# A change to a kernel

A Trainium2 kernel in raw Bass. Each change is traced through the code before it is run; then its result is given, and at the end why.

## The inputs

From the reference program:

~~~python
kernel_name = 'mk_decoder_postln_d1_seqx_r2_1c31dc'
~~~

The reference program's inputs, by name, type and shape:

~~~text
x: float32 [8, 512, 512]
ctx_1024: float32 [8, 512, 512]
L0_attn_qn_w: float32 [512]
L0_attn_qn_b: float32 [512]
L0_attn_q_w: float32 [512, 512]
L0_attn_q_b: float32 [512]
L0_attn_kvn_w: float32 [512]
L0_attn_kvn_b: float32 [512]
L0_attn_kv_w: float32 [512, 1024]
L0_attn_kv_b: float32 [1024]
L0_attn_out_w: float32 [512, 512]
L0_attn_out_b: float32 [512]
L0_attn_ln_w: float32 [32]
L0_attn_ln_b: float32 [32]
L0_attn_rh_w: float32 [512, 1]
L0_attn_rh_b: float32 [1]
L0_xattn_Wq: float32 [512, 512]
L0_xattn_Wk: float32 [512, 512]
L0_xattn_Wv: float32 [512, 512]
L0_ffn_cn_w1: float32 [512, 512]
L0_ffn_cn_b1: float32 [512]
L0_ffn_cn_w2: float32 [512, 256]
L0_ffn_cn_b2: float32 [256]
L0_ffn_cn_w3: float32 [256, 128]
L0_ffn_cn_b3: float32 [128]
L0_ffn_cn_w4: float32 [128, 1]
L0_ffn_cn_b4: float32 [1]
L0_ffn_gc_w1: float32 [512, 256]
L0_ffn_gc_b1: float32 [256]
L0_ffn_gc_w2: float32 [256, 128]
L0_ffn_gc_b2: float32 [128]
L0_ffn_gc_w3: float32 [128, 1]
L0_ffn_gc_b3: float32 [1]
L0_ffn_adaptive_range: float32 [1]
~~~

## The kernel

This version passes the check below. Parts that the changes do not touch are left out, as marked.

~~~python
from contextlib import ExitStack
import numpy as np
import concourse.bass as bass
from concourse import mybir
F32 = mybir.dt.float32
F32R = mybir.dt.float32r
ACT = mybir.ActivationFunctionType
ALU = mybir.AluOpType
AX_X = mybir.AxisListType.X
P = 128
B, S, D = 8, 512, 512
T = S // P
K = D // P
H, HD = 16, 32
G = 4
HG = H // G
GQ = HG * HD
# ... lines 18 to 32 stand in the diff
ROW = 3 * HD
def counts(value):
    return not isinstance(value, int) or value > 0
# ... lines 36 to 39 left out
def rows(dram, b):
    return dram[bass.ds(b, 1)].rearrange("o (t p) d -> p (o t) d", p=P)
# ... lines 42 to 53 left out
def within(done, i):
    return range(done[i - 1] if i else 0, done[i])
ROOM_W, ROOM_Z, ROOM_STACK = 48 * 1024, 48 * 1024, 32 * 1024
class Retention:
    def __init__(self, nc, ctx):
        def sem(name):
            return ctx.enter_context(nc.semaphore("r_" + name))
        with ExitStack() as room:
            def sb(name, shape, dt=F32):
                return room.enter_context(nc.sbuf_tensor("r_" + name, shape, dt))
            self.part = sb("part", [P, 2, 4, S])
            self.xn = sb("xn", [P, 2, T, D])
            self.cn = sb("cn", [P, T, D])
# ... lines 67 to 72 left out
            self.w_hi = sb("w_hi", [P, 3, K, D], F32R)
            self.w_lo = sb("w_lo", [P, 3, K, D], F32R)
# ... lines 75 to 81 left out
    def split_part(self, m, half):
        if m < 2:
            at = slice(half * D // 2, (half + 1) * D // 2)
            return self.raw[m][:, :, half:D:2], self.w_hi[:, m, :, at], self.w_lo[:, m, :, at]
        at = slice(half * K // 2, (half + 1) * K // 2)
        return self.raw[m][:, at, :], self.w_hi[:, m, at, :], self.w_lo[:, m, at, :]
SPLITS = ((0, 0), (0, 1), (2, 0), (2, 1), (1, 0), (1, 1))
SPLIT_AT, OUT_PART_AT, R_STATS_AT, R_NORM_AT = (3, 5, 8, 10), 3, 2, 9
def attention_phase(nc, x, x1, w, ctx_in, w_next, ret):
    ctx = ExitStack()
    with ctx:
        def sb(name, shape, dt=F32):
            return ctx.enter_context(nc.sbuf_tensor("a_" + name, shape, dt))
        def sem(name):
            return ctx.enter_context(nc.semaphore("a_" + name))
        w_hi = sb("w_hi", [P, K, G, 3 * GQ], F32R)
        w_lo = sb("w_lo", [P, K, G, 3 * GQ], F32R)
        zT_hi = sb("zT_hi", [P, K, S], F32R)
        zT_lo = sb("zT_lo", [P, K, S], F32R)
        z = sb("z", [P, T, D])
        qk = sb("qk", [P, T, 2 * HG, HD])
        turn = sb("turn", [P, 2, T * HG * HD])
# ... lines 104 to 115 stand in the diff
        head_b = sb("head_b", [P, HD])
        norm_wb = sb("norm_wb", [P, 4, K])
        cos = sb("cos", [P, T, HD // 2])
# ... lines 119 to 128 left out
        v = sb("v", [P, G, T, GQ])
        mean = sb("mean", [P, 2, T * HG])
        rstd = sb("rstd", [P, 2, T * HG])
        neg_max = sb("neg_max", [P, T, ROW + HG])
# ... lines 133 to 143 stand in the diff
        raw_out = y[:, :, :]
        def ps(name):
            return ctx.enter_context(nc.psum_tensor("a_" + name, [P, S], F32))
        bank_max = [ps("max0"), ps("max1"), ps("max2")]
        bank_exp = [ps("exp0"), ps("exp1")]
        bank_o = ps("o")
        bank_t = [ps("t0"), ps("t1")]
        bank_last = bank_max + bank_t[1:]
        bank_2 = [bank_o] + bank_exp + bank_t[:1]
# ... lines 153 to 158 left out
        qkv_done, qkv_saved = sem("qkv_done"), sem("qkv_saved")
        turned, mean_done, centred, squared = sem("turned"), sem("mean_done"), sem("centred"), sem("squared")
        var_done, n_done = sem("var_done"), sem("n_done")
        nT_done, nThi_done, nTlo_done = sem("nT_done"), sem("nThi_done"), sem("nTlo_done")
        stacked = [sem("stacked%d" % h) for h in range(HG)]
        score_done, max_done, summed = sem("score_done"), sem("max_done"), sem("summed")
        inverted, inverse_done, inverse_saved = sem("inverted"), sem("inverse_done"), sem("inverse_saved")
        maxrow_done, maxrow_saved, maxrow_spread = sem("maxrow_done"), sem("maxrow_saved"), sem("maxrow_spread")
        keyscore_done, exp_done, pv_done = sem("keyscore_done"), sem("exp_done"), sem("pv_done")
        attn_done, attn_high, attnT_done = sem("attn_done"), sem("attn_high"), sem("attnT_done")
        out_done, y_in, y_biased, y_sum, x1_out = sem("out_done"), sem("y_in"), sem("y_biased"), sem("y_sum"), sem("x1_out")
        dve_step, pool_step = sem("dve_step"), sem("pool_step")
        loads_x = [(rh_w[:, :], w["rh_w"].rearrange("n o -> (n o)").partition_broadcast(P)),
                   (rh_b[:, :], w["rh_b"].partition_broadcast(P)), (norm_wb[:, :, :], w["norm_wb"])]
        loads_w = [(raw_q[:, k], w["q_w"].rearrange("(k p) (g n) -> p k g n", p=P, n=GQ)[:, k]) for k in range(K)]
        loads_w += [(raw_kv[:, k], w["kv_w"].rearrange("(k p) (c g n) -> p k c g n", p=P, c=2, n=GQ)[:, k])
                    for k in range(K)]
        loads = []
        loads += [(qkv_bias[:, :, 0:GQ], w["q_b"].rearrange("(g n) -> g n", g=G).partition_broadcast(P))]
        loads += [(qkv_bias[:, :, (c + 1) * GQ:(c + 2) * GQ],
                   w["kv_b"].rearrange("(c g n) -> c g n", c=2, g=G)[c].partition_broadcast(P)) for c in range(2)]
        loads += [(out_bias[:, :], w["out_b"].partition_broadcast(P))]
        loads += [(head_w[:, :], w["ln_w"].partition_broadcast(P)), (head_b[:, :], w["ln_b"].partition_broadcast(P))]
# ... lines 182 to 187 stand in the diff
                    unit(b, g, 4 if b < B - 1 else G - 1 - g, b + 2 < B)
        @block.sync
        def _(sp):
            def regroup(U, par):
                if counts(U - 1):
                    sp.wait_ge(keyscore_done, T * HG * (U - 1))
                sp.wait_ge(nTlo_done, 2 * U + 2)
                for h in range(HG):
                    src = slice(h * HD, (h + 1) * HD)
                    for j, c, parts in ((h, 0, (nT_hi, nT_lo, nT_hi)), (HG + h, 1, (nT_hi, nT_hi, nT_lo))):
                        for r, part in enumerate(parts):
                            sp.dma_start(stack[r * HD:(r + 1) * HD, par, j, :].bitcast(F32), part[src, c, :].bitcast(F32)).then_inc(stacked[h], 16)
            def regroup_side(U, par, s):
                c = SIDES[s]
                sp.wait_ge(nTlo_done, 2 * U + s + 1)
                for h in range(HG):
                    src = slice(h * HD, (h + 1) * HD)
                    j, parts = ((h, (nT_hi, nT_lo, nT_hi)), (HG + h, (nT_hi, nT_hi, nT_lo)))[c]
# ... lines 206 to 220 stand in the diff
                        sp.wait_ge(out_low, 1)
                    sp.dma_start(y[:, :, :], rows(x, b)).then_inc(y_in, 16)
            sp.dma_start(z[:, :, :], rows(x, 0)).then_inc(x_in, 16)
            for dst, src in loads_x:
                sp.dma_start(dst, src).then_inc(load_x, 16)
            for dst, src in loads_w:
                sp.dma_start(dst, src).then_inc(load_w, 16)
            for dst, src in loads:
                sp.dma_start(dst, src).then_inc(load, 16)
            sp.dma_start(raw_out, w["out_w"].rearrange("(k p) n -> p k n", p=P)).then_inc(load_out, 16)
            sp.wait_ge(zT_done, T)
            sp.dma_start(z[:, :, :], rows(x, 1)).then_inc(x_in, 16)
# ... lines 233 to 236 left out
            sp.wait_ge(qkv_done, T * G * B)
            for m in (0, 2, 1):
                sp.dma_start(ret.raw[m], w_next[("Wk", "Wq", "Wv")[m]].rearrange("(k p) n -> p k n", p=P)).then_inc(ret.load_w, 16)
            sp.dma_start(ret.xn[:, 0], rows(x1, 0)).then_inc(ret.x_in[0], 16)
            sp.dma_start(ret.cn[:, :, :], rows(ctx_in, 0)).then_inc(ret.c_in, 16)
            for t in range(T):
                sp.wait_ge(y_sum, T * (B - 1) + t + 1)
                sp.dma_start(x1[B - 1, t * P:(t + 1) * P, :], y[:, t, :]).then_inc(x1_out, 16)
            sp.wait_ge(x1_out, 16 * (B - 1) + 16 * T)
        @block.gpsimd
        def _(pool):
# ... lines 248 to 258 left out
            def rotate(U, s):
# ... lines 260 to 265 left out
                pool.wait_ge(qkv_saved, T * U + T)
# ... lines 267 to 302 left out
            def unit(b, g, left, more):
                U = G * b + g
                if left >= 2:
# ... lines 306 to 311 left out
                if left >= 3:
# ... lines 313 to 341 left out
        def _(dve):
            steps = Steps()
            dve.wait_ge(const_done, 2)
            for half in range(2):
                for h in range(HG):
                    last = nc.vector.tensor_copy(stack[ROW:ROW + HG, half, HG + h, :],
                                                 ident[ROW:ROW + HG, ROW + h:ROW + h + 1].broadcast_to((HG, S)))
            last.then_inc(split_done, 1)
            dve.wait_ge(split_done, 1)
            def x_stats(b, t):
# ... lines 352 to 358 stand in the diff
                for t in range(T):
                    last = nc.vector.bn_aggr(moments[:, t, :], stats[:, t, :])
# ... lines 361 to 383 left out
            def z_low(b, t):
                at = slice(t * P, (t + 1) * P)
# ... lines 386 to 388 left out
            def save_qkv(U, g, t, bank):
                dve.wait_ge(qkv_done, T * U + t + 1)
                if t == 0:
                    if counts(U):
                        dve.wait_ge(turned, 2 * U)
                nc.vector.tensor_tensor(qk[:, t].rearrange("p h i -> p (h i)"), bank[:, 0:2 * GQ],
                                        qkv_bias[:, g, 0:2 * GQ], ALU.add)
                nc.vector.tensor_tensor(v[:, g, t, :], bank[:, 2 * GQ:3 * GQ],
                                        qkv_bias[:, g, 2 * GQ:3 * GQ], ALU.add).then_inc(qkv_saved, 1)
# ... lines 398 to 414 left out
            def turn_low(U, s, bank):
                c = SIDES[s]
                dve.wait_ge(nThi_done, 2 * U + s + 1)
                nc.vector.tensor_tensor(nT_lo[:, c, :], bank[:, :], nT_hi[:, c, :].bitcast(F32),
                                        ALU.subtract).then_inc(nTlo_done, 1)
            def row_max(U, i):
                h, t = divmod(i, T)
# ... lines 422 to 433 left out
            def invert(U, par):
# ... lines 435 to 439 left out
                nc.vector.tensor_copy(inverses[:, :, :].rearrange("p t (h i) -> p t h i", h=HG),
                                      sums[:, par].unsqueeze(3).broadcast_to((P, T, HG, HD))).then_inc(inverted, 1)
# ... lines 442 to 451 stand in the diff
                dve.wait_ge(out_done, T * b + t + 1)
                nc.vector.tensor_tensor(y[:, t, :], bank[:, :], y[:, t, :],
                                        ALU.add).then_inc(y_sum, 1)
            def next_lower(m, half):
                raw, hi, lo = ret.split_part(m, half)
                dve.wait_ge(ret.w_high, SPLITS.index((m, half)) + 1)
# ... lines 458 to 474 left out
            def unit(b, g, left, more):
                U = G * b + g
                for i in range(T * HG):
                    if left == 0 and i == R_STATS_AT:
                        next_stats()
                    if left == 0 and i == R_NORM_AT:
                        next_norm()
                    if left == 0 and i in SPLIT_AT:
                        next_lower(*SPLITS[SPLIT_AT.index(i)])
# ... lines 484 to 501 stand in the diff
                    if g == 3 and more and i == FINAL_AFTER:
# ... lines 503 to 511 stand in the diff
                        invert(U, g % 2)
                    if i == SAVE_MAX_AT and left >= 1:
# ... lines 514 to 516 left out
            def w_lower(k, c, g0, g1):
                raw = raw_q[:, k, g0:g1] if c == 0 else raw_kv[:, k, c - 1, g0:g1]
                at = slice(c * GQ, (c + 1) * GQ)
                return nc.vector.scalar_tensor_tensor(w_lo[:, k, g0:g1, at], raw, norm_wb[:, min(c, 1), k:k + 1],
                                                      w_hi[:, k, g0:g1, at].bitcast(F32), ALU.mult, ALU.subtract)
            def add_bias_products(g0, g1):
                for c in range(3):
                    at = slice(c * GQ, (c + 1) * GQ)
                    last = nc.vector.tensor_tensor(qkv_bias[:, g0:g1, at], qkv_bias[:, g0:g1, at],
                                                   bank_max[c][:, g0 * GQ:g1 * GQ].rearrange("p (g n) -> p g n", n=GQ), ALU.add)
                last.then_inc(dve_step, 1)
                dve.wait_ge(dve_step, steps.next())
            def rotate(U, s):
# ... lines 530 to 535 left out
                dve.wait_ge(qkv_saved, T * U + T)
# ... lines 537 to 549 left out
                last = nc.vector.bn_stats(stats[:, t, :], z[:, t, :])
            last.then_inc(dve_step, 1)
            dve.wait_ge(dve_step, steps.next())
# ... lines 553 to 559 stand in the diff
                    x_shift(0)
            nc.vector.tensor_copy(scratch[:, 0:1], per_step[:, 0:1]).then_inc(x_read, 1)
            for t in range(2):
# ... lines 563 to 574 left out
            for t in range(T):
                save_qkv(0, 0, t, bank_t[t % 2])
# ... lines 577 to 586 left out
            for t in range(2):
                save_qkv(1, 1, t, bank_t[t % 2])
# ... lines 589 to 591 left out
            nc.vector.tensor_tensor(wo_lo[:, :, :], raw_out, wo_hi[:, :, :].bitcast(F32), ALU.subtract).then_inc(out_low, 1)
            for t in range(2, T):
                save_qkv(1, 1, t, bank_t[t % 2])
            x_stats(1, 3)
            turn_low(0, 0, bank_t[0])
# ... lines 597 to 599 left out
            turn_low(0, 1, bank_t[1])
# ... lines 601 to 603 left out
            for t in range(T):
                save_qkv(2, 2, t, bank_2[t])
            for i in range(T * HG):
                row_max(0, i)
                if i == 3:
                    head_var(1, 1, False)
            spread_max(0, 0)
# ... lines 611 to 617 stand in the diff
            next_lower(*SPLITS[-1])
        @block.scalar
        def _(act):
# ... lines 621 to 626 left out
            def z_high(b, t):
                at = slice(t * P, (t + 1) * P)
# ... lines 629 to 631 left out
                nc.scalar.activation(zT_hi[:, :, at], bank_exp[t % 2][:, :].rearrange("p (k n) -> p k n", k=K),
                                     ACT.Copy).then_inc(zhi_done, 1)
# ... lines 634 to 637 left out
            def turn_high(U, s, bank):
# ... lines 639 to 643 left out
                nc.scalar.activation(nT_hi[:, c, :], bank[:, :], ACT.Copy).then_inc(nThi_done, 1)
            def sum_exps(U, par, i):
                h, t = divmod(i, T)
# ... lines 647 to 650 left out
                                     bias=neg_max[:, t, ROW + h:ROW + h + 1],
                                     accum_out=sums[:, par, t, h:h + 1]).then_inc(summed, 1)
            def save_inverse(U):
# ... lines 654 to 660 stand in the diff
                    nc.scalar.activation(stack[ROW:ROW + HG, par, h, :], bank_max[1][ROW:ROW + HG, :],
                                         ACT.Copy).then_inc(maxrow_saved, 1)
            def exps(U, i):
                kt, h = divmod(i, HG)
                if h == 0 and counts(T * U + kt - 1):
# ... lines 666 to 676 stand in the diff
                nc.scalar.activation(hi, raw, ACT.Copy).then_inc(ret.w_high, 1)
            def unit(b, g, left, more):
                U = G * b + g
                for i in range(T * HG):
                    if left == 0 and i in SPLIT_AT:
                        next_higher(*SPLITS[SPLIT_AT.index(i)])
                    if left >= 1 and i >= 1:
                        for m in within(QS_DONE, i - 1):
                            sum_exps(U + 1, (g + 1) % 2, m)
# ... lines 686 to 698 stand in the diff
                            x_norm(b + 1, t)
                        if g == 0 and left == 4 and i == Z_HIGH_AT[t]:
                            z_high(b + 1, t)
                    if i == SAVE_MAX_AT and left >= 1:
                        save_max(U + 1, (g + 1) % 2)
            def w_higher(k, c, g0, g1):
                raw = raw_q[:, k, g0:g1] if c == 0 else raw_kv[:, k, c - 1, g0:g1]
                return nc.scalar.activation(w_hi[:, k, g0:g1, c * GQ:(c + 1) * GQ], raw, ACT.Copy,
# ... lines 707 to 721 left out
            nc.scalar.activation(wo_hi[:, :, :], raw_out, ACT.Copy).then_inc(out_high, 1)
            for s in range(2):
                turn_high(0, s, bank_t[s])
# ... lines 725 to 728 left out
                sum_exps(0, 0, i)
            save_max(0, 0)
# ... lines 731 to 737 stand in the diff
        def _(pe):
            mm = nc.tensor.matmul
# ... lines 740 to 745 left out
            def project(U, g, t, k, bank):
                at = slice(t * P, (t + 1) * P)
                bank = bank[:, 0:3 * GQ]
                mm(bank, zT_hi[:, k, at], w_hi[:, k, g, :], start=k == 0, stop=False)
                mm(bank, zT_hi[:, k, at], w_lo[:, k, g, :], start=False, stop=False)
                last = mm(bank, zT_lo[:, k, at], w_hi[:, k, g, :], start=False, stop=k == K - 1)
# ... lines 752 to 760 left out
            def query_scores(U, par, i):
                h, t = divmod(i, T)
# ... lines 763 to 770 left out
                mm(bank_max[i % NB][:, :], stack[0:ROW, par, h, t * P:(t + 1) * P], stack[0:ROW, par, HG + h, :],
# ... lines 772 to 778 left out
            def key_scores(U, par, i):
                kt, h = divmod(i, HG)
                if i < 2:
                    pe.wait_ge(maxrow_saved, 2 * U + i + 1)
                elif i == 2:
# ... lines 784 to 786 left out
                mm(bank_exp[i % 2][:, :], stack[0:ROW + HG, par, HG + h, kt * P:(kt + 1) * P],
                   stack[0:ROW + HG, par, h, :], start=True, stop=True).then_inc(keyscore_done, 1)
            def weigh(U, g, kt):
                pe.wait_ge(exp_done, T * HG * U + HG * (kt + 1))
                if kt == 0 and counts(U):
                    pe.wait_ge(attnT_done, U)
                for h in range(HG):
                    at = slice(h * HD, (h + 1) * HD)
                    last = mm(bank_o[at, :], v[:, g, kt, at], probs[:, kt % 2, h, :],
                              start=kt == 0, stop=kt == T - 1, tile_position=(0, h * HD))
                last.then_inc(pv_done, 1)
            def spread_inverse(U):
                pe.wait_ge(inverted, U + 1)
# ... lines 800 to 823 stand in the diff
                    if t < one:
                        if t == 1:
                            pe.wait_ge(nTlo_done, 2 * (U + 1) + 2)
                        elif counts(U):
                            pe.wait_ge(inverse_saved, U)
                        else:
                            pe.wait_ge(nTlo_done, 2 * (U + 1) + 1)
                    else:
                        pe.wait_ge(qkv_saved, T * (U + 3) + t + 1 - one)
# ... lines 833 to 855 stand in the diff
                    pe.wait_ge(exp_done, T * HG * U + T * HG - 1 + t)
                else:
                    pe.wait_ge(zlo_done, T * (b + 1) + t - 1)
                transpose_z(b + 1, t)
            def unit(b, g, left, more):
                U = G * b + g
                for i in range(T * HG):
                    if left >= 1:
# ... lines 864 to 870 stand in the diff
                    if i in WEIGH_AT:
                        weigh(U, g, WEIGH_AT.index(i))
                    if left == 0 and OUT_PART_AT <= i < OUT_PART_AT + T * (G - 1):
                        if i == OUT_PART_AT:
                            pe.wait_ge(attnT_done, U)
# ... lines 876 to 886 stand in the diff
                            pe.wait_ge(nTlo_done, 2 * (U + 2) + 1)
                        elif counts(U):
                            pe.wait_ge(inverse_saved, U)
                        spread_inverse(U)
# ... lines 891 to 899 stand in the diff
                transpose_z(0, t)
            def bias_products(g0, g1):
                for c in range(3):
                    for k in range(K):
                        src = raw_q[:, k, g0:g1] if c == 0 else raw_kv[:, k, c - 1, g0:g1]
                        row = 2 if c == 0 else 3
                        last = mm(bank_max[c][:, g0 * GQ:g1 * GQ], norm_wb[:, row, k:k + 1].broadcast_to((P, P)),
                                  src.rearrange("p g n -> p (g n)"), start=k == 0, stop=k == K - 1)
# ... lines 908 to 912 left out
            for g in range(2):
                for t in range(T):
                    if t == 0:
                        pe.wait_ge(w_low, g + 1)
                    if counts(T * g + t - 1):
                        pe.wait_ge(qkv_saved, T * g + t - 1)
                    for k in range(K):
                        project(g, g, t, k, bank_t[t % 2])
                if g == 0:
                    pe.wait_ge(qkv_saved, 1)
                    bias_products(1, G)
            pe.wait_ge(qkv_saved, T + 3)
            turn_heads(0, 0, bank_t[0])
            for t in range(3):
                if t == 2:
                    pe.wait_ge(qkv_saved, T + 4)
                    turn_heads(0, 1, bank_t[1])
                for k in range(K):
                    project(2, 2, t, k, bank_2[t])
            pe.wait_ge(nTlo_done, 1)
# ... lines 933 to 937 left out
            for s in range(2):
                pe.wait_ge(qkv_saved, T * 2 + 3 + s)
                turn_heads(1, s, bank_t[s])
# ... lines 941 to 947 stand in the diff
    ("pair", "now", 2), ("x_stats", "next", 0), ("kq_out", "now", 1), ("rotate", "now", 2), ("pair", "now", 3),
    ("rotate", "now", 3), ("v", "now", 0), ("x_norm", "next", 0), ("kq_out", "now", 2), ("v", "now", 1),
# ... lines 950 to 967 left out
class Coupling:
    def __init__(self, nc, ctx):
        def sem(name):
            return ctx.enter_context(nc.semaphore("f_" + name))
        with ExitStack() as room:
            def sb(name, shape, dt=F32):
                return room.enter_context(nc.sbuf_tensor("f_" + name, shape, dt))
            sb("rest_x", [P, ROOM_W // 4])
            self.xf, self.xn, self.xw = sb("xf", [P, T, D]), sb("xn", [P, T, D]), sb("xw", [P, 2, K, S])
# ... lines 977 to 982 left out
            self.w1_hi, self.w1_lo = sb("w1_hi", [P, K + 2, D], F32R), sb("w1_lo", [P, K + 2, D], F32R)
# ... lines 984 to 1004 left out
def retention_phase(nc, x1, ctx_in, x2, w, ret, w_next, cou):
    with ExitStack() as ctx:
        def sb(name, shape, dt=F32):
            return ctx.enter_context(nc.sbuf_tensor("r_" + name, shape, dt))
# ... lines 1009 to 1018 left out
        v_hi = sb("v_hi", [P, T, D], F32R)
        v_lo = sb("v_lo", [P, T, D], F32R)
# ... lines 1021 to 1025 left out
        bank_t = [ps("t0"), ps("t1")]
        bank_s = [ps("s0"), ps("s1")]
        bank_in = [[bank_even[0], bank_odd[0], bank_even[1], bank_odd[1]], bank_t * 2]
# ... lines 1029 to 1036 left out
        y_done, y_sum, x2_out = sem("y_done"), sem("y_sum"), [sem("x2_out0"), sem("x2_out1")]
# ... lines 1038 to 1046 left out
        def run(eng, do, steps=None, per=0, tables=lambda: None):
# ... lines 1048 to 1051 left out
            with eng.Fori(0, B // 2 - 1) as i:
# ... lines 1053 to 1056 left out
            if steps:
                steps.end(B // 2 - 1)
            a_batch(do, B - 2, 0)
            for name, arg in R_LAST:
                if name in do:
                    do[name](B - 1, 1, arg)
        @block.sync
        def _(sp):
            def load_in(b, par, pairs):
                if counts(16 * pairs):
                    sp.wait_ge(x2_out[par], 16 * pairs)
                sp.dma_start(xn[:, par], rows(x1, b)).then_inc(x_in[par], 16)
                if counts(2 * T * b):
                    sp.wait_ge(t_done, 2 * T * b)
                sp.dma_start(cn[:, :, :], rows(ctx_in, b)).then_inc(c_in, 16)
            def store(b, par):
                sp.wait_ge(y_sum, T * b + T)
                sp.dma_start(rows(x2, b), xn[:, par]).then_inc(x2_out[par], 16)
            for dst, src in loads:
                sp.dma_start(dst, src).then_inc(load, 16)
            with sp.Fori(0, B // 2 - 1) as i:
# ... lines 1078 to 1081 left out
            load_in(B - 1, 1, B // 2 - 1)
            store(B - 2, 0)
            sp.wait_ge(v_done, T * B)
            sp.dma_start(cou.xn[:, :, :], rows(x2, 0)).then_inc(cou.x_in, 16)
# ... lines 1086 to 1089 left out
            for dst, src in loads_w:
                sp.dma_start(dst, src).then_inc(cou.load, 16)
# ... lines 1092 to 1096 left out
            for dst, src in loads_small:
                sp.dma_start(dst, src).then_inc(cou.load_small, 16)
            store(B - 1, 1)
            sp.wait_ge(cou.load_small, 16 * len(loads_small))
            for par in range(2):
                sp.wait_ge(x2_out[par], 16 * (B // 2))
        @block.gpsimd
        def _(pool):
# ... lines 1105 to 1124 left out
            for dst, src, factor in ((0, 0, 0.5), (1, 1, 0.5), (2, 2, 0.3), (3, 2, 0.7)):
                nc.gpsimd.tensor_scalar(cou.derived[:, dst:dst + 1], cou.given[:, src:src + 1], factor, None, ALU.mult)
        @block.vector
        def _(dve):
# ... lines 1129 to 1154 left out
            def multiply(b, par, j):
                m, half = divmod(j, 2)
# ... lines 1157 to 1166 left out
            def kq_low(b, par, j):
                m, half = divmod(j, 2)
# ... lines 1169 to 1191 left out
            def add_out(b, par, t):
                dve.wait_ge(y_done, T * b + t + 1)
                nc.vector.tensor_tensor(xn[:, par, t, :], bank_s[t % 2][:, :], xn[:, par, t, :], ALU.add).then_inc(y_sum, 1)
# ... lines 1195 to 1217 left out
        def _(act):
            def turned(b, par, arg):
# ... lines 1220 to 1227 left out
                nc.scalar.activation(inT_hi[:, m, :, at], bank_in[m][t][:, :].rearrange("p (k n) -> p k n", k=K),
                                     ACT.Copy).then_inc(t_hi, 1)
            def kq_high(b, par, j):
                m, half = divmod(j, 2)
# ... lines 1232 to 1237 left out
            def v_high(b, par, t):
# ... lines 1239 to 1241 left out
                nc.scalar.activation(v_hi[:, t, :], bank_t[t % 2][:, :], ACT.Copy).then_inc(v_hi_done, 1)
            def scores_high(b, par, mt):
                n = S - mt * P
                act.wait_ge(s_masked, T * b + mt + 1)
                nc.scalar.activation(s_hi[:, mt, S - n:S], part[:, mt % 2, 0, 0:n], ACT.Copy).then_inc(s_hi_done, 1)
# ... lines 1247 to 1250 left out
            def next_higher(b, par, i):
                raw, sign, hi, lo = cou.splits()[i]
                act.wait_ge(cou.load, 16 * 4)
                nc.scalar.activation(hi, raw, ACT.Copy, scale=sign).then_inc(cou.split_high, 1)
# ... lines 1255 to 1257 left out
        def _(pe):
            mm = nc.tensor.matmul
# ... lines 1260 to 1263 left out
            def turn(b, par, arg):
# ... lines 1265 to 1277 left out
                src = xn[:, par, t] if m == 0 else cn[:, t]
# ... lines 1279 to 1281 left out
            def project_pair(b, par, j):
                m, half = divmod(j, 2)
                src = 1 - m
# ... lines 1285 to 1303 left out
            def scores(b, par, mt):
# ... lines 1305 to 1308 left out
                if mt < 2:
                    if counts(b):
                        pe.wait_ge(y_sum, T * b)
# ... lines 1312 to 1317 left out
            def weigh(b, par, t):
# ... lines 1319 to 1324 left out
                else:
                    pe.wait_ge(y_sum, T * b + t - 1)
# ... lines 1327 to 1361 left out
def coupling_phase(nc, x2, x3, out, cou):
    with ExitStack() as ctx:
        def sb(name, shape, dt=F32):
            return ctx.enter_context(nc.sbuf_tensor("f_" + name, shape, dt))
# ... lines 1366 to 1424 left out
        def _(sp):
            def load_x(b):
# ... lines 1427 to 1430 left out
                sp.dma_start(xn[:, :, :], rows(x2, b)).then_inc(x_in, 16)
            def store_x(b):
                sp.wait_ge(x_done, T * b + T)
                sp.dma_start(rows(x3, b), xn[:, :, :]).then_inc(x_out, 16)
            def reload_x(b):
# ... lines 1436 to 1439 left out
                sp.dma_start(xf[:, :, :], rows(x3, b)).then_inc(xf_in, 16)
            def store_y(b):
                sp.wait_ge(y_done, T * b + T)
                sp.dma_start(rows(out, b), y[:, :, :]).then_inc(y_out, 16)
# ... lines 1444 to 1455 left out
            sp.wait_ge(y_out, 16 * B)
# ... lines 1457 to 1621 left out
        def _(act):
# ... lines 1623 to 1627 left out
            def turned(b, par, t):
# ... lines 1629 to 1632 left out
                nc.scalar.activation(xT_hi[:, par, :, at], bank_w[t % 3][:, :].rearrange("p (k n) -> p k n", k=K),
                                     ACT.Copy).then_inc(t_hi, 1)
# ... lines 1635 to 1637 left out
            def first_out(b, par, j):
# ... lines 1639 to 1647 left out
                nc.scalar.activation(xw[:, par, j, :], bank[:, :], ACT.Copy).then_inc(first_saved, 1)
            def second_out(b, par, j):
# ... lines 1650 to 1652 left out
                nc.scalar.activation(tw[:, par, j, :], bank_w[(T + K + j) % 3][:, :], ACT.Copy).then_inc(second_saved, 1)
# ... lines 1654 to 1701 left out
            def scale_y(b, par, t):
# ... lines 1703 to 1707 left out
                nc.scalar.activation(y[:, t, :], xf[:, t, :], ACT.Copy, scale=scale[:, 0, t:t + 1]).then_inc(y_scaled, 1)
# ... lines 1709 to 1716 left out
        def _(pe):
            mm = nc.tensor.matmul
# ... lines 1719 to 1822 left out
def xpos_tables():
# ... lines 1824 to 1830 left out
    inverse = f(1) / scale
# ... lines 1832 to 1835 left out
def kernel(**inputs):
# ... lines 1837 to 1840 left out
    def dram(name, a):
        arrays[name] = np.ascontiguousarray(a)
        return nc.dram_tensor(name, arrays[name].shape, mybir.dt.from_np(arrays[name].dtype), kind="ExternalInput").ap()
# ... lines 1844 to 1857 left out
    x1 = nc.dram_tensor("x1", (B, S, D), F32, kind="Internal").ap()
# ... lines 1859 to 1862 left out
~~~

## The check

Each version is built for the chip and then run in the instruction-level simulator with its race detector on. The run must end, and the outputs must be finite and agree with the reference within bounds. A version can fail by a data race, a semaphore race, a deadlock, NaN or inf, wrong values, a read of memory that it has not written, or a refusal by the build. The simulator fills memory that was never written with NaN and refuses most reads of bytes that still belong to an earlier tile.

## Change 1, to the kernel above

~~~diff
--- before.py
+++ after.py
@@ -18,15 +18,16 @@
 EPS = 1e-5
 KS_DONE = tuple(min(4 * (i + 1) // 3, T * HG) for i in range(16))
 QS_DONE = tuple(min(max(4 * (i - 1) // 3, 0), T * HG) for i in range(16))
-PROJECT_DONE = (4, 8, 9, 10, 12, 14, 15, 16, 16, 16, 16, 16, 16, 16, 16, 16)
+PROJECT_DONE = ((4, 6, 8, 9, 11, 12, 13, 14, 15, 16, 16, 16, 16, 16, 16, 16),
+                (4, 8, 9, 10, 12, 14, 15, 16, 16, 16, 16, 16, 16, 16, 16, 16))
 WEIGH_AT = (5, 7, 10, 13)
-TURN_AT, SAVE_AFTER = ((8, 11), (8, 10)), ((0, 1, 4, 7), (0, 1, 4, 7))
-OUT_AT, ADD_AFTER = (4, 5, 7, 9), (4, 6, 8, 10)
+TURN_AT, SAVE_AFTER = ((10, 11), (8, 10)), ((0, 2, 5, 9), (0, 1, 4, 7))
+OUT_DONE, ADD_AFTER = (0, 1, 2, 3, 4, 4, 5, 6, 7, 8, 8, 8, 8, 8, 8, 8), (4, 9)
 Z_AT, Z_HIGH_AT, Z_LOW_AFTER = (12, 12, 13, 13), (13, 13, 14, 14), (13, 13, 14, 14)
 MAX_AT, SAVE_MAX_AT = 14, 14
-X_NORM_AT, STATS_AFTER, FINAL_AFTER, SHIFT_AFTER = (6, 7, 8, 9), (5, 7), 9, 4
+X_NORM_AT, STATS_AFTER, FINAL_AFTER, SHIFT_AFTER = (6, 7, 8, 9), (4, 6), 9, 4
 MEAN_AFTER, VAR_AFTER, SQUARE_AT = (0, 1), (3, 4), (1, 2)
-TURN_HIGH_AT, TURN_LOW_AFTER = ((9, 12), (9, 11)), ((10, 13), (10, 12))
+TURN_HIGH_AT, TURN_LOW_AFTER = ((11, 12), (9, 11)), ((12, 13), (10, 12))
 INVERT_AFTER, INVERSE_AT, INVERSE_SAVE_AT, ATTN_HIGH_AT, ATTN_LOW_AFTER = 6, 11, 12, 0, 0
 NB = 3
 SIDES = (1, 0)
@@ -104,12 +105,11 @@
         n = sb("n", [P, 2, T * HG, HD])
         nT_hi = sb("nT_hi", [P, 2, S], F32R)
         nT_lo = sb("nT_lo", [P, 2, S], F32R)
-        scratch = sb("scratch", [P, D])
         rh_w = sb("rh_w", [P, D])
+        qkv_bias = sb("qkv_bias", [P, G, 3 * GQ])
         stack = sb("stack", [P, 2, 2 * HG, S], F32R)
         wo_hi = sb("wo_hi", [P, K, D], F32R)
         wo_lo = sb("wo_lo", [P, K, D], F32R)
-        qkv_bias = sb("qkv_bias", [P, G, 3 * GQ])
         out_bias = sb("out_bias", [P, D])
         rh_b = sb("rh_b", [P, 1])
         head_w = sb("head_w", [P, HD])
@@ -133,11 +133,11 @@
         probs = sb("probs", [P, 2, HG, S])
         sums = sb("sums", [P, 2, T, HG])
         inverses = sb("inverses", [P, T, GQ])
-        inverse = sb("inverse", [P, S])
-        attnT_hi = sb("attnT_hi", [P, G, S], F32R)
+        inverse = scratch = inverses[:, :, :].rearrange("p t n -> p (t n)")
+        attnT_hi = sb("attnT_hi", [P, G + 1, S], F32R)
         with nc.sbuf_tensor("a_raw_q", [P, K, G, GQ], F32) as raw_q:
             pass
-        attnT_lo = sb("attnT_lo", [P, G, S], F32R)
+        attnT_lo = sb("attnT_lo", [P, G + 1, S], F32R)
         y = sb("y", [P, T, D])
         raw_kv = probs[:, :, :, :].rearrange("p a b c -> p (a b c)").rearrange(
             "p (k c g n) -> p k c g n", k=K, c=2, g=G)
@@ -182,6 +182,8 @@
         loads += [(cos[:, :, :], w["cos"].rearrange("(t p) i -> p t i", p=P)),
                   (sin[:, :, :], w["sin"].rearrange("(t p) i -> p t i", p=P))]
         block = ctx.enter_context(nc.Block())
+        def slot(b, g):
+            return G if g == 0 and b % 2 else g
         def run(unit):
             for b in range(B):
                 for g in range(G):
@@ -206,15 +208,15 @@
                     for r, part in enumerate(parts):
                         sp.dma_start(stack[r * HD:(r + 1) * HD, par, j, :].bitcast(F32), part[src, c, :].bitcast(F32)).then_inc(stacked[h], 16)
             def unit(b, g, left, more):
-                if g == 0 and counts(b):
-                    sp.wait_ge(y_sum, T * b)
-                    sp.dma_start(rows(x1, b - 1), y[:, :, :]).then_inc(x1_out, 16)
                 if g == 1 and more:
                     sp.wait_ge(zT_done, T * (b + 2))
                     sp.dma_start(z[:, :, :], rows(x, b + 2)).then_inc(x_in, 16)
+                if g == 1 and counts(b):
+                    sp.wait_ge(y_sum, T * b)
+                    sp.dma_start(rows(x1, b - 1), y[:, :, :]).then_inc(x1_out, 16)
                 if left >= 2:
                     regroup(G * b + g + 2, g % 2)
-                if g == 0:
+                if g == 1:
                     if counts(b):
                         sp.wait_ge(x1_out, 16 * b)
                     else:
@@ -352,7 +354,7 @@
                 if t == 0:
                     dve.wait_ge(x_in, 16 * (b + 1))
                 nc.vector.bn_stats(stats[:, t, :], z[:, t, :])
-                nc.vector.scalar_tensor_tensor(scratch[:, :], z[:, t, :], 1.0, rh_w[:, :], ALU.mult, ALU.mult,
+                nc.vector.scalar_tensor_tensor(scratch, z[:, t, :], 1.0, rh_w[:, :], ALU.mult, ALU.mult,
                                                accum_out=per_step[:, t:t + 1]).then_inc(dve_step, 1)
                 dve.wait_ge(dve_step, steps.next())
             def x_moments(b):
@@ -442,10 +444,11 @@
             def normalise(W):
                 dve.wait_ge(pv_done, T * W + T)
                 dve.wait_ge(inverse_saved, W + 1)
-                nc.vector.tensor_tensor(bank_o[:, :], bank_o[:, :], inverse[:, :], ALU.mult).then_inc(attn_done, 1)
-            def attn_low(W, g):
+                nc.vector.tensor_tensor(bank_o[:, :], bank_o[:, :], inverse, ALU.mult).then_inc(attn_done, 1)
+            def attn_low(W):
+                at = slot(*divmod(W, G))
                 dve.wait_ge(attn_high, W + 1)
-                nc.vector.tensor_tensor(attnT_lo[:, g, :], bank_o[:, :], attnT_hi[:, g, :].bitcast(F32),
+                nc.vector.tensor_tensor(attnT_lo[:, at, :], bank_o[:, :], attnT_hi[:, at, :].bitcast(F32),
                                         ALU.subtract).then_inc(attnT_done, 1)
             def add_out(b, t, bank):
                 dve.wait_ge(y_biased, T * b + t + 1)
@@ -484,18 +487,18 @@
                     if left >= 1:
                         for m in within(QS_DONE, i):
                             row_max(U + 1, m)
-                    if left >= 3 and i in SAVE_AFTER[g > 0]:
-                        t = SAVE_AFTER[g > 0].index(i)
-                        save_qkv(U + 3, (g + 3) % G, t, bank_t[0 if g == 0 else t % 2])
+                    if left >= 3 and i in SAVE_AFTER[g > 1]:
+                        t = SAVE_AFTER[g > 1].index(i)
+                        save_qkv(U + 3, (g + 3) % G, t, bank_t[0 if g < 2 else t % 2])
                     if i == ATTN_LOW_AFTER and counts(U):
-                        attn_low(U - 1, (g - 1) % G)
+                        attn_low(U - 1)
                     for s in range(2):
                         if left >= 2 and i == MEAN_AFTER[s]:
                             head_mean(U + 2, s)
                         if left >= 2 and i == VAR_AFTER[s]:
                             head_var(U + 2, s, g == 2)
                     for s in range(2):
-                        if left >= 2 and i == TURN_LOW_AFTER[g > 0][s]:
+                        if left >= 2 and i == TURN_LOW_AFTER[g > 1][s]:
                             turn_low(U + 2, s, bank_t[s])
                     if g >= 2 and more and i in STATS_AFTER:
                         x_stats(b + 2, 2 * (g - 2) + STATS_AFTER.index(i))
@@ -503,9 +506,9 @@
                         x_final(b + 2)
                     if g == 0 and left == 4 and i == SHIFT_AFTER:
                         x_shift(b + 1)
+                    if g < 2 and counts(b) and i in ADD_AFTER:
+                        add_out(b - 1, 2 * g + ADD_AFTER.index(i), bank_t[1])
                     for t in range(T):
-                        if g == 0 and counts(b) and i == ADD_AFTER[t]:
-                            add_out(b - 1, t, bank_t[1])
                         if g == 0 and left == 4 and i == Z_LOW_AFTER[t]:
                             z_low(b + 1, t)
                     if i == INVERT_AFTER:
@@ -553,7 +556,7 @@
             x_moments(0)
             dve.wait_ge(load_x, 16 * len(loads_x))
             for t in range(T):
-                nc.vector.scalar_tensor_tensor(scratch[:, :], z[:, t, :], 1.0, rh_w[:, :], ALU.mult, ALU.mult,
+                nc.vector.scalar_tensor_tensor(scratch, z[:, t, :], 1.0, rh_w[:, :], ALU.mult, ALU.mult,
                                                accum_out=per_step[:, t:t + 1]).then_inc(dve_step, 1)
                 dve.wait_ge(dve_step, steps.next())
                 if t == 1:
@@ -611,7 +614,7 @@
             for s in range(2):
                 turn_low(1, s, bank_t[s])
             run(unit)
-            attn_low(G * B - 1, G - 1)
+            attn_low(G * B - 1)
             next_lower(*SPLITS[-2])
             for t in range(T):
                 add_out(B - 1, t, bank_last[t])
@@ -654,7 +657,7 @@
                 act.wait_ge(inverse_done, U + 1)
                 if counts(U):
                     act.wait_ge(attn_done, U)
-                nc.scalar.activation(inverse[:, :], bank_t[0][:, :], ACT.Copy).then_inc(inverse_saved, 1)
+                nc.scalar.activation(inverse, bank_t[0][:, :], ACT.Copy).then_inc(inverse_saved, 1)
             def save_max(U, par):
                 act.wait_ge(maxrow_done, U + 1)
                 for h in range(2):
@@ -666,11 +669,12 @@
                     act.wait_ge(pv_done, T * U + kt - 1)
                 act.wait_ge(keyscore_done, T * HG * U + i + 1)
                 nc.scalar.activation(probs[:, kt % 2, h, :], bank_exp[i % 2][:, :], ACT.Exp).then_inc(exp_done, 1)
-            def attn_hi(W, g):
+            def attn_hi(W):
+                b, g = divmod(W, G)
                 act.wait_ge(attn_done, W + 1)
-                if g == 0 and counts(W):
-                    act.wait_ge(out_done, W)
-                nc.scalar.activation(attnT_hi[:, g, :], bank_o[:, :], ACT.Copy).then_inc(attn_high, 1)
+                if g == 1 and counts(b):
+                    act.wait_ge(out_done, T * b)
+                nc.scalar.activation(attnT_hi[:, slot(b, g), :], bank_o[:, :], ACT.Copy).then_inc(attn_high, 1)
             def next_higher(m, half):
                 raw, hi, lo = ret.split_part(m, half)
                 act.wait_ge(ret.load_w, 16 * 3)
@@ -686,13 +690,13 @@
                     for m in within(KS_DONE, i):
                         exps(U, m)
                     if i == ATTN_HIGH_AT and counts(U):
-                        attn_hi(U - 1, (g - 1) % G)
+                        attn_hi(U - 1)
                     if i == INVERSE_SAVE_AT:
                         save_inverse(U)
                     for s in range(2):
                         if left >= 2 and i == SQUARE_AT[s]:
                             square(U + 2, s)
-                        if left >= 2 and i == TURN_HIGH_AT[g > 0][s]:
+                        if left >= 2 and i == TURN_HIGH_AT[g > 1][s]:
                             turn_high(U + 2, s, bank_t[s])
                     for t in range(T):
                         if g == 0 and left == 4 and i == X_NORM_AT[t]:
@@ -731,7 +735,7 @@
             for s in range(2):
                 turn_high(1, s, bank_t[s])
             run(unit)
-            attn_hi(G * B - 1, G - 1)
+            attn_hi(G * B - 1)
             for m, half in SPLITS[-2:]:
                 next_higher(m, half)
         @block.tensor
@@ -800,24 +804,18 @@
                 for t in range(T):
                     last = nc.tensor.transpose(bank_t[0][:, t * P:(t + 1) * P], inverses[:, t, :], ident[:, :])
                 last.then_inc(inverse_done, 1)
-            def project_out(b, t, bank):
+            def project_out(b, t, g, bank):
                 at = slice(t * P, (t + 1) * P)
-                for g in range(G):
-                    mm(bank[:, :], attnT_hi[:, g, at], wo_hi[:, g, :], start=g == 0, stop=False)
-                    mm(bank[:, :], attnT_hi[:, g, at], wo_lo[:, g, :], start=False, stop=False)
-                    last = mm(bank[:, :], attnT_lo[:, g, at], wo_hi[:, g, :], start=False, stop=g == G - 1)
-                last.then_inc(out_done, 1)
-            def project_out_part(t, g):
-                at = slice(t * P, (t + 1) * P)
-                mm(bank_last[t][:, :], attnT_hi[:, g, at], wo_hi[:, g, :], start=g == 0, stop=False)
-                mm(bank_last[t][:, :], attnT_hi[:, g, at], wo_lo[:, g, :], start=False, stop=False)
-                last = mm(bank_last[t][:, :], attnT_lo[:, g, at], wo_hi[:, g, :], start=False, stop=g == G - 1)
+                src = slot(b, g)
+                mm(bank[:, :], attnT_hi[:, src, at], wo_hi[:, g, :], start=g == 0, stop=False)
+                mm(bank[:, :], attnT_hi[:, src, at], wo_lo[:, g, :], start=False, stop=False)
+                last = mm(bank[:, :], attnT_lo[:, src, at], wo_hi[:, g, :], start=False, stop=g == G - 1)
                 if g == G - 1:
                     last.then_inc(out_done, 1)
             def project_item(b, g, m):
                 U = G * b + g
                 t, k = divmod(m, K)
-                one = 1 if g == 0 else 2
+                one = 1 if g < 2 else 2
                 if k == 0:
                     if m == 0 and g == 1:
                         pe.wait_ge(zlo_done, T * (b + 2))
@@ -833,23 +831,27 @@
                 project(U + 3, (g + 3) % G, t, k, bank_t[t % one])
             def turn_item(b, g, left, s):
                 U = G * b + g
-                if left < 3 and s == 0:
+                if s == 1 and g < 2 and counts(b):
+                    pe.wait_ge(y_sum, T * (b - 1) + 2 * g + 2)
+                elif left < 3 and s == 0:
                     pe.wait_ge(inverse_saved, U)
-                elif left < 3 or g == 0 and s == 1 and not counts(b):
+                elif left < 3 or s == 1 and g < 2:
                     pe.wait_ge(nTlo_done, 2 * (U + 1) + s + 1)
-                elif g == 0 and s == 1:
-                    pe.wait_ge(y_sum, T * b)
                 else:
-                    pe.wait_ge(qkv_saved, T * (U + 3) + (4 if g == 0 else 3 + s))
+                    pe.wait_ge(qkv_saved, T * (U + 3) + (4 if g < 2 else 3 + s))
                 turn_heads(U + 2, s, bank_t[s])
-            def out_item(b, t):
-                U = G * b
-                if t == 0:
-                    pe.wait_ge(attnT_done, U)
-                    pe.wait_ge(nTlo_done, 2 * (U + 1) + 2)
-                else:
-                    pe.wait_ge(y_sum, T * (b - 1) + t)
-                project_out(b - 1, t, bank_t[1])
+            def out_item(b, g, m):
+                U = G * b + g
+                half, of = divmod(m, G)
+                t = 2 * g + half
+                if of == 0:
+                    if g == 0 and half == 0:
+                        pe.wait_ge(attnT_done, U)
+                    if half == 0:
+                        pe.wait_ge(nTlo_done, 2 * (U + 1) + 2)
+                    else:
+                        pe.wait_ge(y_sum, T * (b - 1) + t)
+                project_out(b - 1, t, of, bank_t[1])
             def z_item(b, t):
                 U = G * b
                 if t < 2:
@@ -864,7 +866,7 @@
                         for m in within(QS_DONE, i):
                             query_scores(U + 1, (g + 1) % 2, m)
                     if left >= 3:
-                        for m in within(PROJECT_DONE, i):
+                        for m in within(PROJECT_DONE[g > 1], i):
                             project_item(b, g, m)
                     for m in within(KS_DONE, i):
                         key_scores(U, g % 2, m)
@@ -876,11 +878,12 @@
                             pe.wait_ge(summed, T * HG * (U + 1))
                             pe.wait_ge(maxrow_saved, 2 * (U + 1))
                             pe.wait_ge(nTlo_done, 2 * (U + 1))
-                        project_out_part(*divmod(i - OUT_PART_AT, G - 1))
+                        t, of = divmod(i - OUT_PART_AT, G - 1)
+                        project_out(B - 1, t, of, bank_last[t])
                     if i == MAX_AT and left >= 1:
                         transpose_max(U + 1)
                     for s in range(2):
-                        if left >= 2 and i == TURN_AT[g > 0][s]:
+                        if left >= 2 and i == TURN_AT[g > 1][s]:
                             turn_item(b, g, left, s)
                     if i == INVERSE_AT:
                         if left >= 2:
@@ -891,9 +894,9 @@
                     for t in range(T):
                         if g == 0 and left == 4 and i == Z_AT[t]:
                             z_item(b, t)
-                    for t in range(T):
-                        if g == 0 and counts(b) and i == OUT_AT[t]:
-                            out_item(b, t)
+                    if g < 2 and counts(b):
+                        for m in within(OUT_DONE, i):
+                            out_item(b, g, m)
             for t in range(T):
                 if t >= 2:
                     pe.wait_ge(zlo_done, t - 1)
@@ -941,7 +944,7 @@
             run(unit)
             pe.wait_ge(attnT_done, G * B)
             for t in range(T):
-                project_out_part(t, G - 1)
+                project_out(B - 1, t, G - 1, bank_last[t])
 R_DVE_STEPS = 4
 R_STAGES = [
     ("pair", "now", 0), ("rotate", "now", 0), ("pair", "now", 1), ("rotate", "now", 1), ("kq_out", "now", 0),
~~~

### Trace

Step 1. Hunks in order.
- Constants: PROJECT_DONE gains a row for g<2; TURN_AT, SAVE_AFTER, TURN_HIGH_AT and TURN_LOW_AFTER get new first rows; OUT_AT becomes OUT_DONE; ADD_AFTER and STATS_AFTER change. INVERSE_AT stays 11.
- SBUF: `scratch` and `inverse` become views of `inverses`; `qkv_bias` moves before `stack`; attnT_hi/lo gain a fifth slot.
- `slot(b, g)`: slot 4 for g=0 of odd b.
- sync: the x1 store and x reload of y move to g=1.
- DVE: scratch views, `attn_low(W)`, the [g > 1] tables, two adds per unit for g<2.
- ACT: `attn_hi(W)` waits on out_done at g=1; the [g > 1] tables.
- PE: `project_out` per group, `one` = 1 for g<2, new waits in turn_item and out_item, `within(OUT_DONE, i)`.

Step 2. Space and layout. Two 2048 B tensors go (D·4 and S·4), and two slots of 2048 B come, so the sum is unchanged. Offsets: w_hi and w_lo end at 49152, nT_lo at 94208. Old: scratch to 96256, rh_w to 98304, stack from there. New: rh_w to 96256, qkv_bias (6144 B) to 102400, stack from 102400. Does something that retention preloads land in live data? If its 48 KiB of w_hi/w_lo sit at 49152..98304, which omitted lines decide, the top 2048 B meet qkv_bias, last read by save_qkv(31) in unit 28, before the splits of unit 31. raw_q (8192 B) still lies inside the larger attnT_lo (10240 B). The layout holds on that reading.

Step 3. Aliases on `inverses`. invert(U) writes after i=6; PE transposes it at i=11 and raises inverse_done; `act.wait_ge(inverse_done, U + 1)` precedes the ACT write of `inverse`. normalise(U) reads after `inverse_saved, U + 1`. In the next unit `attn_low(U - 1)` at i=0 waits for attn_high, which follows attn_done, so that read is over before x_stats writes scratch at i=4 or 6. At i=6, x_stats stands before invert in the code and ends with a dve_step wait. The views are flattened to [P, 512], matching operand shapes. Other scratch uses in omitted lines cannot be judged.

Step 4. Projections for g<2, bank_t[0] alone. PROJECT_DONE[0] gives 4, 6, 8, 9, 11, 12, 13, 14, 15, 16 at i=0..9. Item 4 (t=1) at i=1 waits for qkv_saved of t=0, which DVE does after i=0. Item 8 at i=3 needs save t=1 (after i=2). Item 12 at i=6 needs save t=2 (after i=5). Item 15 is issued at i=9 and save t=3 is at i=9. Each save comes after its projection's iteration, so no cycle forms here.

Step 5. Turn and inverse, unit U=0 (b=0, g=0, left=4). PE at i=10 runs turn_item s=0: left≥3 and s=0 goes to the last branch, `qkv_saved, T * 3 + 4` = 16, met by save t=3 at i=9. turn_heads(2, 0, bank_t[0]) is issued. PE at i=11 runs turn_item s=1: counts(0) is false, so the wait is nTlo_done ≥ 2·1+1+1 = 4. Before the units, turn_low ran for (0,0), (0,1), (1,0), (1,1), so nTlo_done is 4 and it passes.
PE then reaches `if i == INVERSE_AT`, still i=11, with left ≥ 2: `pe.wait_ge(nTlo_done, 2 * (U + 2) + 1)`, which is ≥ 5. Only turn_low(2, 0) supplies the fifth increment.

Step 6. When does DVE reach turn_low(2, 0)? `if left >= 2 and i == TURN_LOW_AFTER[g > 1][s]` with g=0, s=0 gives i=12; formerly it was 10. ACT's part, turn_high(2, 0), is at ACT i=11. It follows exps(0, 14) and exps(0, 15), since KS_DONE[10]=14 and KS_DONE[11]=16. Those key scores are issued by PE in i=11 ahead of the inverse block, so ACT can get there.
DVE in i=12 begins with `for m in within(QS_DONE, i): row_max(U + 1, m)`. QS_DONE[11] = 40//3 = 13 and QS_DONE[12] = 44//3 = 14, so m=13. row_max(1, 13) needs the scores of query_scores(1, 13). PE issues these under the same `within(QS_DONE, i)`, at PE i=12.

Step 7. Is there any other route? PE is in order and stands at i=11 on nTlo_done ≥ 5. query_scores(1, 13) follows that wait in PE's stream. DVE's turn_low(2, 0) follows row_max(1, 13) in DVE's stream. The Trainium skill states that VectorE is strict FIFO, and PE's reorder window only pulls weight loads ahead of matmuls, with matmuls in program order. Waits in one stream are therefore not bypassed. The body of row_max is left out, but it reads bank_max written by query_scores, and score_done exists for that; a missing wait there would have been a race in the passing version.
Cycle: PE (nTlo_done=5) → DVE turn_low(2,0) → DVE row_max(1,13) → PE query_scores(1,13) → PE.
Check against the old tables: turn low was after DVE i=10, where row_max had needed only m<12, issued by PE i≤10. That closed. The g>1 row keeps 10 and stays sound; the g<2 row does not.

Step 8. Remaining places. Out items: OUT_DONE reaches 4 at i=4 (index 4), stays 4 at i=5, and reaches 8 at i=9; adds follow i=4 and 9; turn s=1 at i=11 waits for y_sum T(b-1)+2g+2, covering both adds. Item 4 at i=6 waits for y_sum T(b-1)+2g+1, which the add after i=4 supplies. Slots: for odd b, attn(b,0) goes to slot 4 while batch b-1 is still read in slot 0. For even b it writes slot 0 while b-1 reads slot 4. g=1 is written in unit g=2, after the out items of g=0 and g=1, and ACT waits for out_done T·b. The y reload waits on x1_out 16·b in g=1, after y_sum T·b. None of these waits is reached before unit 4; the first reload comes earlier.

Step 9. Weighing. The aliases, the layout and the slots appear ordered on the printed lines. The inverse at PE i=11 waiting for a turn_low placed after DVE i=12 forms a cycle already in unit 0, on every schedule, before any output projection. The forecast is that the run does not end: PE and VectorE wait on each other, and ScalarE behind them.

Verdict before the run: it deadlocks (chance of passing: 4 in 100).

### Result

The version deadlocked.

~~~text
DeadlockException: Deadlock detected!
simulate(): machine quiescent with 27 timeline(s) still parked — deadlock:
  core 0 I-1103: parked on SemWait { wait: SyncWait { sync_type: semaphore, id: 133, ant_name: Some("a_mean_done"), wait_mode: sem_ge_imm, wait_value: Some(7), wait_reg: None }, receive_overhead_ns: 35 }
  core 0 I-129: parked on SemWait { wait: SyncWait { sync_type: semaphore, id: 140, ant_name: Some("a_nTlo_done"), wait_mode: sem_ge_imm, wait_value: Some(6), wait_reg: None }, receive_overhead_ns: 0 }
  core 0 I-2647: parked on SemWait { wait: SyncWait { sync_type: semaphore, id: 145, ant_name: Some("a_score_done"), wait_mode: sem_ge_imm, wait_value: Some(30), wait_reg: None }, receive_overhead_ns: 7 }
[cut]
~~~

## Trying a fix

Steps 5 to 7 found this cycle. `a_score_done` at 30 is row_max(1, 13), 16 + 13 + 1; `a_nTlo_done` at 6 is likely regroup(2), parked behind it. The message is cut before PE's wait for 5. The entry 12 in TURN_LOW_AFTER must become 11.

~~~diff
--- before.py
+++ after.py
@@ -28,5 +28,5 @@
 X_NORM_AT, STATS_AFTER, FINAL_AFTER, SHIFT_AFTER = (6, 7, 8, 9), (4, 6), 9, 4
 MEAN_AFTER, VAR_AFTER, SQUARE_AT = (0, 1), (3, 4), (1, 2)
-TURN_HIGH_AT, TURN_LOW_AFTER = ((11, 12), (9, 11)), ((12, 13), (10, 12))
+TURN_HIGH_AT, TURN_LOW_AFTER = ((11, 12), (9, 11)), ((11, 13), (10, 12))
 INVERT_AFTER, INVERSE_AT, INVERSE_SAVE_AT, ATTN_HIGH_AT, ATTN_LOW_AFTER = 6, 11, 12, 0, 0
 NB = 3
~~~

At DVE i=11 only row_max(U + 1, 12) precedes turn_low, and PE issues its scores at i=11 before the inverse block. ACT's turn_high at i=11 needs exps 14 and 15, whose key scores also precede that block. Counts and space stay the same. The remaining risk is in paths that unit 0 hid: Pool's left-out use of y_in after the reload moved to g=1, and left-out uses of scratch. The printed waits there look sound. Chance of passing: 82 in 100.

The patched version passed the check.

The run confirms that turn_low at DVE i=11 frees PE's inverse block, and that nothing else stopped the simulated run; the patched version was not run on a chip. The patch cures the fault and keeps the change. It gives up the index of slack between turn_high and turn_low. "must become 11" is too strong: by the printed lines 10 closes as well, since row_max then needs nothing from PE's i=11.

## Why change 1 failed

Waits in one stream are met in order, so whatever stands in front of a producer counts as part of the wait for it. This comes from the code, and from the Trainium skill's strict FIFO for VectorE and in-order matmuls for PE. Before the change the table's first row had turn_low at 10, behind row_max calls whose scores PE had already issued. A chip would hang too (not run).

The trace in hindsight. Steps 5 to 7 decided it. Recounted, their table entries and the prologue's count hold. Step 7 rested on the left-out body of row_max, and the message's `a_score_done` wait confirms the one predicted. The layout of step 2 and the aliases and slots of steps 3 and 8 are not settled by the failing run. The patched version keeps all of them and passes the simulator, which settles nothing about a chip. Steps 2 and 3 left omitted lines open.

To carry over. When a schedule table moves a producer later in one engine's static stream, list every wait for its semaphore in the other streams, and check that the work queued ahead of the producer does not itself need, directly or through another engine, something the waiting engine issues after that wait.
